# A change to a kernel

A Trainium2 kernel in raw Bass. Each change is traced through the code before it is run; then its result is given, and at the end why.

## The inputs

The reference program's inputs, by name, type and shape:

~~~text
L0_attn_x: float32 [4, 512, 256]
L0_attn_W_q: float32 [256, 256]
L0_attn_W_kv: float32 [256, 256]
L0_attn_W_o: float32 [256, 256]
L0_ffn_router_w: float32 [8, 256]
L0_ffn_w1: float32 [8, 256, 64]
L0_ffn_w2: float32 [8, 64, 256]
L0_ffn_w3: float32 [8, 256, 64]
L1_attn_Wq: float32 [256, 256]
L1_attn_bq: float32 [256]
L1_attn_Wk: float32 [256, 256]
L1_attn_bk: float32 [256]
L1_attn_Wv: float32 [256, 256]
L1_attn_bv: float32 [256]
L1_attn_Wg: float32 [256, 256]
L1_attn_bg: float32 [256]
L1_ffn_gate_w: float32 [256, 8]
L1_ffn_w1: float32 [8, 256, 1024]
L1_ffn_b1: float32 [8, 1024]
L1_ffn_w2: float32 [8, 1024, 256]
L1_ffn_b2: float32 [8, 256]
L1_ffn_wd: float32 [8, 256, 32]
L1_ffn_wu: float32 [8, 32, 256]
L1_ffn_sw1: float32 [256, 1024]
L1_ffn_sb1: float32 [1024]
L1_ffn_sw2: float32 [1024, 256]
L1_ffn_sb2: float32 [256]
L1_ffn_swd: float32 [256, 32]
L1_ffn_swu: float32 [32, 256]
~~~

## The kernel

This version passes the check below. Parts that the changes do not touch are left out, as marked.

~~~python
from contextlib import ExitStack
import numpy as np
import concourse.bass as bass
from concourse import mybir
ALU = mybir.AluOpType
ACT = mybir.ActivationFunctionType
AX = mybir.AxisListType
F32, F16, BF16, U32 = mybir.dt.float32, mybir.dt.float16, mybir.dt.bfloat16, mybir.dt.uint32
P = 128
NSEQ, SEQ, D = 4, 512, 256
T = NSEQ * SEQ
NT = T // P
TPS = SEQ // P
HT = NT // 2
KC = D // P
NH = 16
E = 8
FF0 = 64
C0 = E * FF0 // P
HID = 1024
HC = HID // P
RANK = 32
CAP = int(T * 1.25 / E)
SLOTS = 2 * CAP
ST = SLOTS // P
WS = 64.0
LORA = 3 * RANK
# ... lines 28 to 33 stand in the diff
GATHER = (2, 3, 0, 1)
FINAL = ((8, 12), (0, 4), (4, 8), (12, 14), (14, 16))
# ... lines 36 to 44 left out
    def next(self):
        self.done += 1
        return self.trip * self.per + (self.base + self.done)
def build(nc, a, out):
    ctx = ExitStack()
    with ctx:
        def sb(name, shape, dt):
            return ctx.enter_context(nc.sbuf_tensor(name, shape, dt))
# ... lines 53 to 56 left out
        big = [sb(f"big{k}", [P, NT * D], F32) for k in range(3)]
        toks = [r[:, :].rearrange("p (t d) -> p t d", t=NT) for r in big]
        xn = toks[0]
        aq = toks[0]
        kvn = toks[1]
        ffn = toks[2]
# ... lines 63 to 65 left out
        xTb = ybuf[:, 0:2048].bitcast(BF16).rearrange("p (k t) -> p k t", k=KC)
# ... lines 67 to 71 left out
        ffn0 = hlf[:, 2048:4096].bitcast(BF16).rearrange("p (k f) -> p k f", k=KC)
        ffn0b = hlf[:, 4096:5120].bitcast(BF16).rearrange("p (c d) -> p c d", c=C0)
        hg = [hh[:, 0:C0, 0:SEQ], hlf[:, 0:C0 * SEQ].rearrange("p (c n) -> p c n", c=C0)]
        g3T = hh[:, C0:HC, :].rearrange("p c n -> p (c n)")[0:3 * E, 0:T].bitcast(BF16)
        early = sb("early", [P, 5120], F32)
        natural = early[:, 0:2048].rearrange("p (k f) -> p k f", k=KC)
        wqkv = early[:, 2048:3072].rearrange("p (k f) -> p k f", k=KC)
        woT = early[:, 3072:3584].rearrange("p (k f) -> p k f", k=KC)
        dft = early[:, 3584:4096].rearrange("p (k f) -> p k f", k=KC)
        idft = early[:, 4096:4608].rearrange("p (k f) -> p k f", k=KC)
        w2n = big[1][:, 0:1024].rearrange("p (c d) -> p c d", c=C0)
# ... lines 83 to 90 stand in the diff
        onehot = early[:, :].bitcast(F16).rearrange("p (t k c) -> p t k c", t=NT, k=2)
        xg = [early[:, q * 1280:(q + 1) * 1280].bitcast(F16).rearrange("p (c f) -> p c f", c=ST) for q in range(2)]
        xgT = [early[:, 2560 + q * 1280:3840 + q * 1280].bitcast(F16)
               .rearrange("p (h k n) -> p h k n", h=2, k=KC) for q in range(2)]
        stA = sb("stA", [P, 2048], F32)
        stB = sb("stB", [P, 2048], F32)
        wa1 = sb("wa1", [P, 2, KC, 4 * D], F16)
        work = sb("work", [P, 2560], F32)
        cw = work[:, 0:512].rearrange("p (k d) -> p k d", k=KC)
        sq = [work[:, 512 + q * 512:1024 + q * 512] for q in range(2)]
        zT = [work[:, 1536 + q * 256:1792 + q * 256].rearrange("p (k n) -> p k n", k=KC) for q in range(2)]
        kcp = [work[:, q * 256:(q + 1) * 256] for q in range(2)]
        sig = [work[:, 512 + q * 256:768 + q * 256] for q in range(2)]
        qg = [work[:, 1024 + q * 256:1280 + q * 256] for q in range(TPS)]
        hf = [work[:, q * 512:(q + 1) * 512] for q in range(3)]
# ... lines 106 to 122 stand in the diff
        ident = sb("ident", [P, P], F32)
        ident16 = sb("ident16", [P, P], F16)
# ... lines 125 to 127 left out
        masks = sb("masks", [P, 4], F32)
# ... lines 129 to 132 left out
        sel = sb("sel", [3 * E, C0, P], BF16)
# ... lines 134 to 139 left out
        mx = sb("mx", [P, 2, NT], F32)
        rk = sb("rk", [P, 2, NT], F32)
        gt = sb("gt", [P, 4, NT], F32)
        oh = sb("oh", [P, NT, 2, E], F32)
        lg2, cand, gate, gateb = (ybuf[:, 2048 + k * P:2048 + (k + 1) * P].rearrange("p (t e) -> p t e", t=NT)
                                  for k in range(4))
        g3f = work[:, 2048:2432].rearrange("p (t c e) -> p t c e", t=NT, c=3)
        g3 = sb("g3", [P, NT, 3, E], BF16)
# ... lines 148 to 161 left out
        bank = [ctx.enter_context(nc.psum_tensor(f"bank{k}", [P, 512], F32)) for k in range(8)]
        xs_dram = nc.dram_tensor("xs_rows", (T, 2 * D), F16, kind="Internal").ap()
        y_dram = nc.dram_tensor("y_rows", (E * SLOTS, D), F32, kind="Internal").ap()
        def sem(name):
            return ctx.enter_context(nc.semaphore(name))
# ... lines 167 to 173 left out
        s_stA_in = sem("stA_in")
        s_stB_in = sem("stB_in")
        s_ones_set = sem("ones_set")
# ... lines 177 to 183 stand in the diff
        s_w1_lo = sem("w1_lo")
# ... lines 185 to 197 left out
        s_lg_set = sem("lg_set")
        s_gate_diff = sem("gate_diff")
        s_gate_exp = sem("gate_exp")
        s_gate_parts = sem("gate_parts")
        s_gT_ready = sem("gT_ready")
        s_gT_set = sem("gT_set")
# ... lines 204 to 208 left out
        s_z_ready = sem("z_ready")
        s_zT_ready = sem("zT_ready")
        s_s0_ready = sem("s0_ready")
        s_up_ready = sem("up_ready")
        s_gate_up = sem("gate_up")
        s_exp_ready = sem("exp_ready")
        s_den_ready = sem("den_ready")
        s_recip_ready = sem("recip_ready")
        s_silu0 = sem("silu0")
# ... lines 218 to 237 left out
        s_act_link = sem("act_link")
        s_dve_link = sem("dve_link")
        s_pool_link = sem("pool_link")
# ... lines 241 to 243 left out
        s_cum_ready = sem("cum_ready")
        s_y0_ready = sem("y0_ready")
        s_y_ready = sem("y_ready")
        s_z_made = sem("z_made")
        s_s_set = sem("s_set")
        s_x1_used = sem("x1_used")
        s_x3_rounded = sem("x3_rounded")
        s_y0_set = sem("y0_set")
# ... lines 252 to 258 left out
        s_spectra = sem("spectra")
        s_zT_copied = sem("zT_copied")
        s_hg_ready = sem("hg_ready")
        s_xgT_ready = sem("xgT_ready")
        s_y_stored = [sem(f"y_stored{q}") for q in range(2)]
        free = {
            "cum_ready": 1,
            "y0_ready": 1,
            "y_ready": 1,
            "z_made": 2,
            "s_set": 2,
# ... lines 270 to 291 left out
        def _(sp):
            sp.sem_inc(s_cum_ready, free["cum_ready"])
            sp.sem_inc(s_y0_ready, free["y0_ready"])
            sp.sem_inc(s_y_ready, free["y_ready"])
            sp.sem_inc(s_z_made, free["z_made"])
            sp.sem_inc(s_s_set, free["s_set"])
            sp.sem_inc(s_x1_used, free["x1_used"])
            sp.sem_inc(s_x3_rounded, free["x3_rounded"])
            sp.sem_inc(s_y0_set, free["y0_set"])
# ... lines 301 to 307 left out
            sp.sem_inc(s_spectra, free["spectra"])
            sp.sem_inc(s_zT_copied, free["zT_copied"])
            sp.sem_inc(s_hg_ready, free["hg_ready"])
# ... lines 311 to 322 left out
            sp.dma_start(natural, kp(a["w13_0"])).then_inc(s_ffn0_in, 16)
# ... lines 324 to 329 stand in the diff
            with sp.Fori(0, NSEQ) as b:
                sp.wait_ge(s_rows_lo, b + 1)
                sp.dma_start(xs_dram[bass.ts(b, SEQ), :].rearrange("(j p) d -> p j d", p=P),
                             xsp[:, bass.ts(b, TPS), :, :].rearrange("p j h d -> p j (h d)")).then_inc(s_rows_stored, 16)
            def load(e):
                sp.wait_ge(s_w1_lo, e + 1)
                sp.dma_start(stAv, a["w1"][bass.ts(e, D), :].rearrange("(k p) f -> p k f", p=P)).then_inc(s_stA_in, 16)
# ... lines 337 to 363 left out
        def _(pool):
# ... lines 365 to 369 left out
            g.tensor_scalar(rwf[:, :, :, :], rwf[:, :, :, :], WS, None, ALU.mult).then_inc(s_pool_link, 1)
            pool.wait_ge(s_pool_link, link.next())
# ... lines 372 to 377 stand in the diff
            pool.wait_ge(s_ffn0_in, 32)
            g.tensor_copy(ffn0b, w2n).then_inc(s_prep, 1)
            g.tensor_copy(ffn0, natural).then_inc(s_prep, 1)
            pool.wait_ge(s_small_in, 16 * 8)
            g.tensor_scalar(wuf, wuf, WS, None, ALU.mult).then_inc(s_pool_link, 1)
# ... lines 383 to 403 left out
            with pool.Fori(0, NSEQ) as b:
                link.enter(b, TPS)
                prefix(b, 0)
                for j in range(TPS):
                    pool.wait_ge(s_z_made, b * TPS + (j + 1) + free["z_made"])
                    apart(pool)
                    g.tensor_tensor(zb[:, j, NH:P], zb[:, j, NH:P], zb[:, j, P + NH:D], ALU.subtract).then_inc(s_pool_link, 1)
                    pool.wait_ge(s_pool_link, link.next())
# ... lines 412 to 420 stand in the diff
                for r in range(3):
                    ins = g.tensor_copy(wdh[:, :, k, r * RANK:(r + 1) * RANK], wdf[:, k, :, :])
            ins.then_inc(s_pool_link, 1)
            pool.wait_ge(s_pool_link, link.next())
            for k in range(KC):
                for r in range(3):
# ... lines 427 to 447 stand in the diff
                apart(pool)
                g.tensor_copy(xsp[:, seq, 0, :], xn[:, seq, :]).then_inc(s_rows_hi, 1)
                pool.wait_ge(s_rows_hi, b + 1)
                apart(pool)
                g.tensor_tensor(xsp[:, seq, 1, :], xn[:, seq, :], xsp[:, seq, 0, :], ALU.subtract).then_inc(s_rows_lo, 1)
# ... lines 453 to 509 left out
        def _(pe):
# ... lines 511 to 531 left out
            def cumulate(b, j, layer):
                t = b * TPS + j
                pe.wait_ge((s_spectra, s_kvprod)[layer], t + 1 + (free["spectra"], 0)[layer])
                pe.wait_ge((s_z_made, s_cum_used)[layer], t - 1 + free["z_made"])
                dst = bank[(0, 6)[layer] + j % 2][:, 0:D]
                def tile(k):
                    return kvn[:, bass.ds(k, 1), :].rearrange("p o d -> p (o d)")
                ins = mm(dst, tri[:, :], tile(t), start=True, stop=(j == 0))
                if j == 1:
                    ins = mm(dst, ones[:, :], tile(t - 1), start=False, stop=True)
                elif j > 1:
                    pe.wait_ge(s_pfx_ready, b * 2 + (layer * 2 * NSEQ + j - 1))
                    ins = mm(dst, ones[:, :], pfx[j - 2][:, :], start=False, stop=True)
                ins.then_inc(s_cum_ready, 1)
# ... lines 546 to 566 left out
            with pe.Fori(0, NSEQ) as b:
                for j in range(TPS):
                    t = b * TPS + j
                    pe.wait_ge(s_spectra, t + (1 - TPS) + free["spectra"])
                    for k in range(KC):
                        last = split_mm(bank[4 + j][:, :], tok(t, k, xTh), tok(t, k, xTl),
                                        wp0[:, 0, k, :], wp0[:, 1, k, :], k == 0, k == KC - 1)
# ... lines 574 to 658 stand in the diff
                    t = b * TPS + j
                    pe.wait_ge(s_qg_made, t - 1 + free["qg_made"])
                    for w in range(2):
# ... lines 662 to 664 left out
                        for k in range(KC):
                            last = split_mm(dst, tok(t, k, xTh), tok(t, k, xTl), wa1[:, 0, k, cs], wa1[:, 1, k, cs],
# ... lines 667 to 759 left out
        def _(act):
            link = Links()
            fn = nc.scalar.activation
            def copy(dst, src, **kw):
                return fn(dst, src, ACT.Copy, **kw)
# ... lines 765 to 780 left out
            def deviations(layer, h):
                half = slice(h * HT, (h + 1) * HT)
                act.wait_ge(s_var_ready, 2 * layer + h + 1)
                fn(sd[:, half], var[:, half], ACT.Sqrt).then_inc(s_sd_ready, 1)
# ... lines 785 to 802 left out
            with act.Fori(0, NSEQ) as b:
                for j in range(TPS + 1):
                    if j < TPS:
                        t = b * TPS + j
                        act.wait_ge(s_proj_ready, t + 1)
                        fn(sq[j % 2], bank[4 + j][:, :], ACT.Square).then_inc(s_squares, 1)
                    if j > 0:
# ... lines 810 to 870 stand in the diff
                act.wait_ge(s_stB_in, n * 16 + 16)
                copy(w2p[q][:, 0, :, :].rearrange("p k f -> p (k f)"), stB[:, :], scale=WS).then_inc(s_w2_hi, 1)
            tables("sqrt_and_others")
# ... lines 874 to 878 left out
            def gates(b):
                for j in range(TPS):
                    t = b * TPS + j
                    act.wait_ge(s_kvq_ready, t + 1)
                    act.wait_ge(s_qg_made, t - 1 + free["qg_made"])
                    copy(kcp[j % 2], bank[j % 2][:, 0:D]).then_inc(s_k_copied, 1)
                    fn(sig[j % 2], bank[2 + j % 2][:, D:2 * D], ACT.Sigmoid, scale=1.0 / WS).then_inc(s_sig_ready, 1)
# ... lines 886 to 927 left out
            for t0, t1 in FINAL:
# ... lines 929 to 932 left out
                fn(ffn[:, t0:t1, :], ffn[:, t0:t1, :], ACT.Silu).then_inc(s_silu1, 1)
        @block.vector
        def _(dve):
# ... lines 936 to 941 stand in the diff
                ins.then_inc(s_stats_ready, 1)
            def variances(layer, h):
                half = slice(h * HT, (h + 1) * HT)
                dve.wait_ge(s_stats_ready, layer * NSEQ + (h + 1) * NSEQ // 2)
                for t in range(h * HT, (h + 1) * HT):
                    ins = v.bn_aggr(mv[:, t, :], stt[:, t, :])
# ... lines 948 to 963 left out
            def bcast(m, shape):
                return m.unsqueeze(2).to_broadcast(shape)
# ... lines 966 to 968 left out
            def top2(layer):
                dve.wait_ge(s_lg_set, layer + 1)
                if layer == 0:
                    dve.wait_ge(s_consts_in, 16 * 8)
                rev = rev8[:, :].unsqueeze(1).to_broadcast([P, NT, E])
                for k in range(2):
                    src = lg[:, :, :] if k == 0 else lg2
                    v.reduce_max(mx[:, k, :], src, axis=AX.X).then_inc(s_dve_link, 1)
                    dve.wait_ge(s_dve_link, link.next())
                    v.tensor_tensor(cand, src, bcast(mx[:, k, :], [P, NT, E]), ALU.is_equal).then_inc(s_dve_link, 1)
                    dve.wait_ge(s_dve_link, link.next())
                    v.tensor_tensor(cand, cand, rev, ALU.mult).then_inc(s_dve_link, 1)
                    dve.wait_ge(s_dve_link, link.next())
                    v.reduce_max(rk[:, k, :], cand, axis=AX.X).then_inc(s_dve_link, 1)
                    dve.wait_ge(s_dve_link, link.next())
                    v.tensor_tensor(oh[:, :, k, :], rev, bcast(rk[:, k, :], [P, NT, E]), ALU.is_equal).then_inc(s_dve_link, 1)
                    dve.wait_ge(s_dve_link, link.next())
                    if k == 0:
                        v.scalar_tensor_tensor(lg2, oh[:, :, 0, :], -3.0e38, lg[:, :, :], ALU.mult, ALU.add).then_inc(s_dve_link, 1)
                        dve.wait_ge(s_dve_link, link.next())
# ... lines 989 to 1013 left out
            with dve.Fori(0, NSEQ) as b:
                link.enter(b, TPS)
                for j in range(TPS + 1):
# ... lines 1017 to 1021 left out
                    if j > 0:
                        t = b * TPS + (j - 1)
                        dve.wait_ge(s_norms, t + 1)
                        v.reciprocal(nrm[:, 2, bass.ds(t, 1), :], nrm[:, 1, bass.ds(t, 1), :]).then_inc(s_dve_link, 1)
                        dve.wait_ge(s_dve_link, link.next())
                        for w, dst in ((0, aq), (1, kvn)):
                            r = nrm[:, 2, bass.ds(t, 1), w * NH:(w + 1) * NH].to_broadcast([P, D // NH, NH])
                            ins = v.tensor_tensor(dst[:, bass.ds(t, 1), :].rearrange("p o (k h) -> p (o k) h", h=NH),
                                                  bank[4 + j - 1][:, w * D:(w + 1) * D].rearrange("p (k h) -> p k h", h=NH),
# ... lines 1031 to 1119 stand in the diff
            scales(1, 1)
# ... lines 1121 to 1296 left out
    turn = 2 * np.pi * k * m / n
# ... lines 1298 to 1312 left out
    masks = np.zeros((P, 4), np.float32)
    masks[RANK:2 * RANK, 0] = 1.0
    masks[LORA + 1, 0] = 1.0
    masks[1, 1] = 1.0
    masks[2 * RANK:LORA, 2] = 1.0
    sel = np.zeros((3 * E, C0, P), np.float32)
# ... lines 1319 to 1360 left out
~~~

## The check

Each version is built for the chip and then run in the instruction-level simulator with its race detector on. The run must end, and the outputs must be finite and agree with the reference within bounds. A version can fail by a data race, a semaphore race, a deadlock, NaN or inf, wrong values, a read of memory that it has not written, or a refusal by the build. The simulator fills memory that was never written with NaN and refuses most reads of bytes that still belong to an earlier tile.

## Change 1, to the kernel above

~~~diff
--- before.py
+++ after.py
@@ -28,6 +28,8 @@
 LROWS = LORA + 2
 UNITS = HC + 1
 EPS = 1e-5
+CHUNKS = NSEQ * C0
+LEAD = TPS
 EARLY = 2
 U0, M0 = EARLY * UNITS, EARLY * TPS
 U1, M1 = U0 + 2 * E * UNITS, M0 + E * ST
@@ -83,8 +85,6 @@
         eb16 = early[:, 0:4096].bitcast(BF16).rearrange("p (w c n) -> p w c n", w=4, c=C0)
         x1b, x3b, eb, rb = (eb16[:, w, :, :] for w in range(4))
         lnb = early[:, 4096:5120].rearrange("p (q n) -> p q n", q=2)
-        zb = early[:, 0:1024].rearrange("p (j d) -> p j d", j=TPS)
-        uv = early[:, 1024:2048].rearrange("p (j h d) -> p j h d", j=TPS, h=2)
         nrm = early[:, 2048:3584].rearrange("p (w t h) -> p w t h", w=3, t=NT)
         xsp = early[:, 0:4096].bitcast(F16).rearrange("p (t h d) -> p t h d", t=NT, h=2)
         ygat = [toks[0], early[:, 0:NT * D].rearrange("p (t d) -> p t d", t=NT)]
@@ -106,17 +106,19 @@
         a3 = work[0:LROWS, 1536:1856].bitcast(F16)
         t16 = work[0:LORA, 1856:2112].bitcast(F16)
         tm = work[0:LORA, 2112:2368].bitcast(F16)
+        zb = work[:, 512:1536].rearrange("p (j d) -> p j d", j=TPS)
+        uv = stB[:, 0:1024].rearrange("p (j h d) -> p j h d", j=TPS, h=2)
         wuf = big[2][0:LROWS, 0:2304].rearrange("p (e d) -> p e d", e=E + 1)
         wut = big[2][0:LROWS, 2304:3456].bitcast(F16).rearrange("p (e d) -> p e d", e=E + 1)
         wdf = big[2][:, 3456:4032].rearrange("p (k e r) -> p k e r", k=KC, e=E + 1)
-        abf = big[1][0:2, 1024:2048]
-        abt = big[1][0:2, 2048:2560].bitcast(F16)
         self32 = big[1][0:3 * E, 2560:3072].rearrange("p (c n) -> p c n", c=C0)
         wus = sb("wus", [LROWS, E + 1, D], F16)
         wdh = sb("wdh", [P, E + 1, KC, LORA], F16)
         wdl = sb("wdl", [P, E + 1, KC, LORA], F16)
         b1 = sb("b1", [P, E + 1, HC], F32)
         ab2 = sb("ab2", [2, 4 * D], F16)
+        abf = sb("abf", [P, 4 * D // P], F32)
+        abh = sb("abh", [P, 2, 4 * D // P], F16)
         rwf = sb("rwf", [P, 2, KC, E], F32)
         rwh = sb("rwh", [P, 2, KC, E], F16)
         rwl = sb("rwl", [P, 2, KC, E], F16)
@@ -177,7 +179,10 @@
         s_router_split = sem("router_split")
         s_prep = sem("prep")
         s_wa_split = sem("wa_split")
+        s_wa_hi = sem("wa_hi")
+        s_added = sem("added")
         s_bias_in = sem("bias_in")
+        s_bias_split = sem("bias_split")
         s_ab_set = sem("ab_set")
         s_w1_hi = sem("w1_hi")
         s_w2_hi = sem("w2_hi")
@@ -324,6 +329,11 @@
             stAv = stA[:, :].rearrange("p (k f) -> p k f", k=KC)
             stBv = stB[:, :].rearrange("p (c d) -> p c d", c=HC)
             sp.dma_start(stAv, kp(a["w_attn"])).then_inc(s_stA_in, 16)
+            sp.dma_start(abf[:, :], a["b_attn"].rearrange("o (p j) -> (o p) j", p=P)).then_inc(s_bias_in, 16)
+            sp.wait_ge(s_bias_split, 1)
+            for q in range(2):
+                sp.dma_start(ab2[q:q + 1, :], abh[:, q, :]).then_inc(s_ab_set, 16)
+            sp.wait_ge(s_z_ready, NT)
             sp.dma_start(stBv, kp(a["sw2"])).then_inc(s_stB_in, 16)
             sp.wait_ge(s_wa_split, 1)
             sp.dma_start(stAv, kp(a["sw1"])).then_inc(s_stA_in, 16)
@@ -372,6 +382,12 @@
             g.tensor_copy(rwh[:, :, :, :], rwf[:, :, :, :]).then_inc(s_pool_link, 1)
             pool.wait_ge(s_pool_link, link.next())
             g.tensor_tensor(rwl[:, :, :, :], rwf[:, :, :, :], rwh[:, :, :, :], ALU.subtract).then_inc(s_router_split, 1)
+            pool.wait_ge(s_bias_in, 16)
+            g.tensor_scalar(abf[:, :], abf[:, :], WS, None, ALU.mult).then_inc(s_pool_link, 1)
+            pool.wait_ge(s_pool_link, link.next())
+            g.tensor_copy(abh[:, 0, :], abf[:, :]).then_inc(s_pool_link, 1)
+            pool.wait_ge(s_pool_link, link.next())
+            g.tensor_tensor(abh[:, 1, :], abf[:, :], abh[:, 0, :], ALU.subtract).then_inc(s_bias_split, 1)
             pool.wait_ge(s_consts_in, 8 * 16)
             g.tensor_copy(ident16[:, :], ident[:, :])
             g.tensor_copy(sel[:, :, :], self32)
@@ -412,9 +428,6 @@
                     apart(pool)
                     g.tensor_tensor(zb[:, j, P + NH:D], uv[:, j, 0, NH:P], uv[:, j, 1, NH:P], ALU.add).then_inc(s_z_ready, 1)
             link.leave(NSEQ * TPS)
-            pool.wait_ge(s_cum_ready, NT + free["cum_ready"])
-            for q in range(2):
-                g.dma_start(abf[q:q + 1, :], a["b_attn"]).then_inc(s_bias_in, 16)
             g.tensor_scalar(wdf, wdf, WS, None, ALU.mult).then_inc(s_pool_link, 1)
             pool.wait_ge(s_pool_link, link.next())
             for k in range(KC):
@@ -427,21 +440,12 @@
                     rs = slice(r * RANK, (r + 1) * RANK)
                     ins = g.tensor_tensor(wdl[:, :, k, rs], wdf[:, k, :, :], wdh[:, :, k, rs], ALU.subtract)
             ins.then_inc(s_prep, 1)
-            pool.wait_ge(s_stA_in, 16)
-            g.tensor_scalar(stA[:, :], stA[:, :], WS, None, ALU.mult).then_inc(s_pool_link, 1)
-            pool.wait_ge(s_pool_link, link.next())
-            g.tensor_copy(wa1[:, 0, :, :].rearrange("p k f -> p (k f)"), stA[:, :]).then_inc(s_pool_link, 1)
-            pool.wait_ge(s_pool_link, link.next())
-            g.tensor_tensor(wa1[:, 1, :, :].rearrange("p k f -> p (k f)"), stA[:, :],
-                            wa1[:, 0, :, :].rearrange("p k f -> p (k f)"), ALU.subtract).then_inc(s_wa_split, 1)
-            pool.wait_ge(s_bias_in, 32)
-            g.tensor_scalar(abf, abf, WS, None, ALU.mult).then_inc(s_pool_link, 1)
-            pool.wait_ge(s_pool_link, link.next())
-            g.tensor_copy(abt, abf).then_inc(s_pool_link, 1)
-            pool.wait_ge(s_pool_link, link.next())
-            g.tensor_scalar(abt, abt, masks[0:2, 1:2], None, ALU.mult).then_inc(s_pool_link, 1)
-            pool.wait_ge(s_pool_link, link.next())
-            g.tensor_tensor(ab2[:, :], abf, abt, ALU.subtract).then_inc(s_ab_set, 1)
+            for b in range(NSEQ - 1):
+                seq = slice(b * TPS, (b + 1) * TPS)
+                pool.wait_ge(s_silu0, b + 1)
+                g.tensor_tensor(ffn[:, seq, :], ffn[:, seq, :], s[:, seq, :], ALU.mult).then_inc(s_pool_link, 1)
+                pool.wait_ge(s_pool_link, link.next())
+                g.tensor_tensor(x[:, seq, :], x[:, seq, :], ffn[:, seq, :], ALU.add).then_inc(s_added, 1)
             with pool.Fori(0, NSEQ) as b:
                 seq = bass.ts(b, TPS)
                 pool.wait_ge(s_xn_ready, b * TPS + (NT + TPS))
@@ -574,85 +578,85 @@
                     last.then_inc(s_proj_ready, 1)
             pe.wait_ge(s_spectra, NT + free["spectra"])
             pe.wait_ge(s_lg_set, 1)
-            with pe.Fori(0, NSEQ) as b:
-                def turn(j):
-                    t = b * TPS + j
-                    pe.wait_ge(s_z_ready, t + 1)
-                    pe.wait_ge(s_zT_copied, t - 1 + free["zT_copied"])
-                    for k in range(KC):
-                        last = nc.tensor.transpose(bank[2 + j % 2][:, k * P:(k + 1) * P],
-                                                   zb[:, j, k * P:(k + 1) * P], ident[:, :])
-                    last.then_inc(s_zT_ready, 1)
-                def project(j):
-                    t = b * TPS + j
-                    pe.wait_ge(s_zT_copied, t + 1 + free["zT_copied"])
-                    pe.wait_ge(s_s_set, t - 1 + free["s_set"])
-                    for k in range(KC):
-                        last = mm(bank[4 + j % 2][:, 0:D], zT[j % 2][:, k, :], cw[:, k, :],
-                                  start=(k == 0), stop=(k == KC - 1))
-                    last.then_inc(s_s0_ready, 1)
-                cumulate(b, 0, 0)
-                cumulate(b, 1, 0)
-                turn(0)
-                cumulate(b, 2, 0)
-                turn(1)
-                project(0)
-                cumulate(b, 3, 0)
-                turn(2)
-                project(1)
-                turn(3)
-                project(2)
-                project(3)
-            pe.wait_ge(s_s_set, NT + free["s_set"])
-            pe.wait_ge(s_zT_copied, NT + free["zT_copied"])
-            pe.wait_ge(s_gate_parts, 1)
-            for t in range(NT):
-                last = nc.tensor.transpose(bank[t // TPS][0:3 * E, (t % TPS) * P:(t % TPS + 1) * P],
-                                           g3f[:, t, :, :].rearrange("p c e -> p (c e)"), ident[:, :])
-            last.then_inc(s_gT_ready, 1)
-            pe.wait_ge(s_gT_set, TPS)
-            pe.wait_ge(s_prep, 2)
+            def turn(t):
+                pe.wait_ge(s_z_ready, t + 1)
+                pe.wait_ge(s_zT_copied, t + free["zT_copied"])
+                for k in range(KC):
+                    last = nc.tensor.transpose(bank[2][:, k * P:(k + 1) * P], zb[:, t % TPS, k * P:(k + 1) * P], ident[:, :])
+                last.then_inc(s_zT_ready, 1)
+            def project(t):
+                pe.wait_ge(s_zT_copied, t + 1 + free["zT_copied"])
+                pe.wait_ge(s_s_set, t + free["s_set"])
+                for k in range(KC):
+                    last = mm(bank[3][:, 0:D], zT[t % 2][:, k, :], cw[:, k, :], start=(k == 0), stop=(k == KC - 1))
+                last.then_inc(s_s0_ready, 1)
+            def turn_gates():
+                pe.wait_ge(s_gate_parts, 1)
+                for b in range(NSEQ):
+                    if b > 1:
+                        pe.wait_ge(s_gT_set, b - 1)
+                    for j in range(TPS):
+                        last = nc.tensor.transpose(bank[6 + b % 2][0:3 * E, j * P:(j + 1) * P],
+                                                   g3f[:, b * TPS + j, :, :].rearrange("p c e -> p (c e)"), ident[:, :])
+                    last.then_inc(s_gT_ready, 1)
+                pe.wait_ge(s_gT_set, NSEQ)
             def up(n):
                 b, c = divmod(n, C0)
                 cols = slice(b * SEQ, (b + 1) * SEQ)
-                pe.wait_ge(s_x1_used, n - 1 + free["x1_used"])
+                pe.wait_ge(s_x1_used, n + free["x1_used"])
                 for k in range(KC):
-                    mm(bank[n % 2][:, :], ffn0[:, k, c * P:(c + 1) * P], xTb[:, k, cols], start=(k == 0), stop=(k == KC - 1))
-                pe.wait_ge(s_x3_rounded, n - 1 + free["x3_rounded"])
+                    mm(bank[4][:, :], ffn0[:, k, c * P:(c + 1) * P], xTb[:, k, cols], start=(k == 0), stop=(k == KC - 1))
+                pe.wait_ge(s_x3_rounded, n + free["x3_rounded"])
                 for k in range(KC):
-                    last = mm(bank[2 + n % 2][:, :], ffn0[:, k, E * FF0 + c * P:E * FF0 + (c + 1) * P], xTb[:, k, cols],
+                    last = mm(bank[5][:, :], ffn0[:, k, E * FF0 + c * P:E * FF0 + (c + 1) * P], xTb[:, k, cols],
                               start=(k == 0), stop=(k == KC - 1))
                 last.then_inc(s_up_ready, 1)
             def gate_up(n):
                 b, c = divmod(n, C0)
-                pe.wait_ge(s_hg_ready, n - 1 + free["hg_ready"])
-                mm(bank[4 + n % 2][:, :], sel[:, c, :], g3T[:, b * SEQ:(b + 1) * SEQ], start=True, stop=True).then_inc(s_gate_up, 1)
-            def down(b):
+                pe.wait_ge(s_hg_ready, n + free["hg_ready"])
+                mm(bank[6][:, :], sel[:, c, :], g3T[:, b * SEQ:(b + 1) * SEQ], start=True, stop=True).then_inc(s_gate_up, 1)
+            def down(b, h):
+                last_half = (b, h) == (NSEQ - 1, 1)
                 pe.wait_ge(s_hg_ready, b * C0 + C0 + free["hg_ready"])
-                for h in range(2):
-                    pe.wait_ge(s_y0_set, b * 2 + (h - 1) + free["y0_set"])
-                    for j in (2 * h, 2 * h + 1):
-                        for c in range(C0):
-                            last = mm(bank[6 + h][:, (j % 2) * D:(j % 2 + 1) * D], hg[b % 2][:, c, j * P:(j + 1) * P],
-                                      ffn0b[:, c, :], start=(c == 0), stop=(c == C0 - 1))
-                    last.then_inc(s_y0_ready, 1)
-            for n in range(NSEQ * C0 + 1):
-                if n < NSEQ * C0:
+                if not last_half:
+                    pe.wait_ge(s_y0_set, b * 2 + h + free["y0_set"])
+                for j in (2 * h, 2 * h + 1):
+                    for c in range(C0):
+                        last = mm(bank[6 if last_half else 7][:, (j % 2) * D:(j % 2 + 1) * D],
+                                  hg[b % 2][:, c, j * P:(j + 1) * P], ffn0b[:, c, :], start=(c == 0), stop=(c == C0 - 1))
+                last.then_inc(s_y0_ready, 1)
+            pe.wait_ge(s_spectra, NT + free["spectra"])
+            pe.wait_ge(s_lg_set, 1)
+            pe.wait_ge(s_prep, 2)
+            for i in range(CHUNKS + LEAD + 1):
+                n = i - LEAD
+                if 0 <= n < CHUNKS:
                     up(n)
-                if n > 0:
+                if i < NT:
+                    cumulate(i // TPS, i % TPS, 0)
+                if 1 <= i <= NT:
+                    turn(i - 1)
+                if 2 <= i <= NT + 1:
+                    project(i - 2)
+                if n == 0:
+                    turn_gates()
+                if 0 < n:
                     gate_up(n - 1)
-                if n >= C0 + 2 and n % C0 == 2:
-                    down(n // C0 - 1)
-            down(NSEQ - 1)
+                if n >= C0 + 2 and n % C0 in (2, 3):
+                    down(n // C0 - 1, n % C0 - 2)
+            for h in range(2):
+                down(NSEQ - 1, h)
             pe.wait_ge(s_hg_ready, NT + free["hg_ready"])
             pe.wait_ge(s_x3_rounded, NT + free["x3_rounded"])
             pe.wait_ge(s_x1_used, NT + free["x1_used"])
+            pe.wait_ge(s_zT_copied, NT + free["zT_copied"])
+            pe.wait_ge(s_s_set, NT + free["s_set"])
             for h in range(2):
                 transpose_xn(1, h)
             pe.wait_ge(s_xT_lo, 2 * NT + free["xT_lo"])
             router(1, 4)
             pe.wait_ge(s_wa_split, 1)
-            pe.wait_ge(s_ab_set, 1)
+            pe.wait_ge(s_ab_set, 32)
             pe.wait_ge(s_y0_set, 2 * NSEQ + free["y0_set"])
             def sequence1(b):
                 def project1(j):
@@ -810,61 +814,71 @@
                         t = b * TPS + (j - 1)
                         act.wait_ge(s_sumsq, t + 1)
                         fn(nrm[:, 1, bass.ds(t, 1), :], nrm[:, 0, bass.ds(t, 1), :], ACT.Sqrt).then_inc(s_norms, 1)
-            def spectra_out(b):
-                for j in range(TPS + 1):
-                    if j < TPS:
-                        t = b * TPS + j
-                        act.wait_ge(s_zT_ready, t + 1)
-                        act.wait_ge(s_s_set, t - 1 + free["s_set"])
-                        copy(zT[j % 2], bank[2 + j % 2][:, 0:D].rearrange("p (k n) -> p k n", k=KC)).then_inc(s_zT_copied, 1)
-                    if j > 0:
-                        t = b * TPS + (j - 1)
-                        act.wait_ge(s_s0_ready, t + 1)
-                        copy(s[:, bass.ds(t, 1), :].rearrange("p o d -> p (o d)"), bank[4 + (j - 1) % 2][:, 0:D]).then_inc(s_s_set, 1)
-            spectra_out(0)
+            def turned_z(t):
+                act.wait_ge(s_zT_ready, t + 1)
+                act.wait_ge(s_s_set, t - 1 + free["s_set"])
+                copy(zT[t % 2], bank[2][:, 0:D].rearrange("p (k n) -> p k n", k=KC)).then_inc(s_zT_copied, 1)
+            def attention_out(t):
+                act.wait_ge(s_s0_ready, t + 1)
+                copy(s[:, t, :], bank[3][:, 0:D]).then_inc(s_s_set, 1)
+            def round_and_exp(n):
+                c = n % C0
+                act.wait_ge(s_up_ready, n + 1)
+                act.wait_ge(s_hg_ready, n - 3 + free["hg_ready"])
+                copy(x3b[:, c, :], bank[5][:, :]).then_inc(s_x3_rounded, 1)
+                act.wait_ge(s_x1_used, n + 1 + free["x1_used"])
+                fn(eb[:, c, :], x1b[:, c, :], ACT.Exp, scale=-1.0).then_inc(s_exp_ready, 1)
+            def reciprocal(n):
+                c = n % C0
+                act.wait_ge(s_den_ready, n + 1)
+                fn(lnb[:, c % 2, :], eb[:, c, :], ACT.Ln).then_inc(s_act_link, 1)
+                act.wait_ge(s_act_link, link.next())
+                fn(rb[:, c, :], lnb[:, c % 2, :], ACT.Exp, scale=-1.0).then_inc(s_recip_ready, 1)
+            def ffn_out(b, h, f):
+                act.wait_ge(s_y0_ready, b * 2 + (h + 1) + free["y0_ready"])
+                fn(ffn[:, b * TPS + 2 * h:b * TPS + 2 * h + 2, :],
+                   bank[6 if (b, h) == (NSEQ - 1, 1) else 7][:, :].rearrange("p (t d) -> p t d", t=2), f).then_inc(s_y0_set, 1)
+            def silu0(b):
+                seq = ffn[:, b * TPS:(b + 1) * TPS, :]
+                fn(seq, seq, ACT.Silu).then_inc(s_silu0, 1)
             tables("natural_log_exp_and_others")
-            act.wait_ge(s_gate_diff, 1)
-            fn(gt[:, 1, :], gt[:, 0, :], ACT.Exp, scale=1.0 / WS).then_inc(s_gate_exp, 1)
-            with act.Fori(1, NSEQ) as b:
-                spectra_out(b)
-            act.wait_ge(s_gT_ready, 1)
-            for b in range(NSEQ):
-                copy(g3T[:, b * SEQ:(b + 1) * SEQ], bank[b][0:3 * E, :]).then_inc(s_gT_set, 1)
-            for n in range(NSEQ * C0 + 4):
-                if n < NSEQ * C0:
-                    c = n % C0
-                    act.wait_ge(s_up_ready, n + 1)
-                    act.wait_ge(s_hg_ready, n - 3 + free["hg_ready"])
-                    copy(x3b[:, c, :], bank[2 + n % 2][:, :]).then_inc(s_x3_rounded, 1)
-                    act.wait_ge(s_x1_used, n + 1 + free["x1_used"])
-                    fn(eb[:, c, :], x1b[:, c, :], ACT.Exp, scale=-1.0).then_inc(s_exp_ready, 1)
-                if 0 < n <= NSEQ * C0:
-                    c = (n - 1) % C0
-                    act.wait_ge(s_den_ready, n)
-                    fn(lnb[:, c % 2, :], eb[:, c, :], ACT.Ln).then_inc(s_act_link, 1)
-                    act.wait_ge(s_act_link, link.next())
-                    fn(rb[:, c, :], lnb[:, c % 2, :], ACT.Exp, scale=-1.0).then_inc(s_recip_ready, 1)
-                if n >= C0 + 3 and n % C0 == 3:
-                    b = n // C0 - 1
-                    if b == NSEQ - 1:
-                        tables("sqrt_and_others")
-                        deviations(1, 0)
-                    if b == 0:
-                        act.wait_ge(s_prep, 3)
-                    if b == NSEQ - 1:
-                        act.wait_ge(s_prep, 4)
-                    if b % 2 == 1:
-                        tables("silu_and_others")
-                        act.wait_ge(s_y0_set, 2 * b + free["y0_set"])
-                        seq = ffn[:, (b - 1) * TPS:b * TPS, :]
-                        fn(seq, seq, ACT.Silu).then_inc(s_silu0, 1)
-                    for h in range(2):
-                        act.wait_ge(s_y0_ready, b * 2 + (h + 1) + free["y0_ready"])
-                        ins = fn(ffn[:, b * TPS + 2 * h:b * TPS + 2 * h + 2, :],
-                                 bank[6 + h][:, :].rearrange("p (t d) -> p t d", t=2), ACT.Silu if b % 2 else ACT.Copy)
-                        ins.then_inc(s_y0_set, 1)
-                    if b == 1:
-                        tables("natural_log_exp_and_others")
+            for i in range(CHUNKS + LEAD + 1):
+                n = i - LEAD
+                if 0 <= n < CHUNKS:
+                    round_and_exp(n)
+                if 1 <= i <= NT:
+                    turned_z(i - 1)
+                if 2 <= i <= NT + 1:
+                    attention_out(i - 2)
+                if i == 1:
+                    act.wait_ge(s_gate_diff, 1)
+                    fn(gt[:, 1, :], gt[:, 0, :], ACT.Exp, scale=1.0 / WS).then_inc(s_gate_exp, 1)
+                    act.wait_ge(s_stA_in, 16)
+                    copy(wa1[:, 0, :, :].rearrange("p k f -> p (k f)"), stA[:, :], scale=WS).then_inc(s_wa_hi, 1)
+                if n == 0:
+                    for b in range(NSEQ):
+                        act.wait_ge(s_gT_ready, b + 1)
+                        copy(g3T[:, b * SEQ:(b + 1) * SEQ], bank[6 + b % 2][0:3 * E, :]).then_inc(s_gT_set, 1)
+                if 0 < n:
+                    reciprocal(n - 1)
+                if n == C0 + 2:
+                    act.wait_ge(s_prep, 3)
+                if n >= C0 + 2 and n % C0 in (2, 3):
+                    ffn_out(n // C0 - 1, n % C0 - 2, ACT.Copy)
+                if n == 2 * C0 + 3:
+                    tables("silu_and_others")
+                    act.wait_ge(s_y0_set, 4 + free["y0_set"])
+                    silu0(0)
+                    silu0(1)
+                    tables("natural_log_exp_and_others")
+            tables("sqrt_and_others")
+            deviations(1, 0)
+            act.wait_ge(s_prep, 4)
+            tables("silu_and_others")
+            act.wait_ge(s_y0_set, 2 * (NSEQ - 1) + free["y0_set"])
+            silu0(2)
+            for h in range(2):
+                ffn_out(NSEQ - 1, h, ACT.Silu)
             def split_high(n, q):
                 act.wait_ge(s_stA_in, n * 16 + 32)
                 copy(w1p[q][:, 0, :, :].rearrange("p k f -> p (k f)"), stA[:, :], scale=WS).then_inc(s_w1_hi, 1)
@@ -936,6 +950,8 @@
             link = Links()
             v = nc.vector
             def statistics(b, layer):
+                if layer == 1 and b < NSEQ - 1:
+                    dve.wait_ge(s_added, b + 1)
                 for j in range(TPS):
                     ins = v.bn_stats(stt[:, bass.ds(b * TPS + j, 1), :].rearrange("p o c -> p (o c)"),
                                      x[:, bass.ds(b * TPS + j, 1), :].rearrange("p o d -> p (o d)"))
@@ -1031,89 +1047,92 @@
                                                   r, ALU.mult)
                         ins.then_inc(s_spectra, 1)
             link.leave(NT)
-            def products(b):
-                for j in range(TPS):
-                    t = b * TPS + j
-                    dve.wait_ge(s_cum_ready, t + 1 + free["cum_ready"])
-                    dve.wait_ge(s_zT_copied, t - 3 + free["zT_copied"])
-                    cum = bank[j % 2]
-                    q = aq[:, bass.ds(t, 1), :].rearrange("p o d -> p (o d)")
-                    v.tensor_tensor(uv[:, j, 0, :], q[:, 0:P], cum[:, P:D], ALU.mult)
-                    v.tensor_tensor(uv[:, j, 1, :], q[:, P:D], cum[:, 0:P], ALU.mult)
-                    v.tensor_tensor(zb[:, j, :], q, cum[:, 0:D], ALU.mult).then_inc(s_z_made, 1)
+            def products(t):
+                j = t % TPS
+                dve.wait_ge(s_cum_ready, t + 1 + free["cum_ready"])
+                dve.wait_ge(s_zT_copied, t - 3 + free["zT_copied"])
+                cum = bank[j % 2]
+                v.tensor_tensor(uv[:, j, 0, :], aq[:, t, 0:P], cum[:, P:D], ALU.mult)
+                v.tensor_tensor(uv[:, j, 1, :], aq[:, t, P:D], cum[:, 0:P], ALU.mult)
+                v.tensor_tensor(zb[:, j, :], aq[:, t, :], cum[:, 0:D], ALU.mult).then_inc(s_z_made, 1)
+            def gates():
+                dve.wait_ge(s_gate_exp, 1)
+                v.tensor_scalar(gt[:, 2, :], gt[:, 1, :], 1.0, None, ALU.add).then_inc(s_dve_link, 1)
+                dve.wait_ge(s_dve_link, link.next())
+                v.reciprocal(gt[:, 2, :], gt[:, 2, :]).then_inc(s_dve_link, 1)
+                dve.wait_ge(s_dve_link, link.next())
+                v.tensor_tensor(gt[:, 3, :], gt[:, 1, :], gt[:, 2, :], ALU.mult).then_inc(s_dve_link, 1)
+                dve.wait_ge(s_dve_link, link.next())
+                v.tensor_tensor(gate, oh[:, :, 0, :], bcast(gt[:, 2, :], [P, NT, E]), ALU.mult)
+                v.tensor_tensor(gateb, oh[:, :, 1, :], bcast(gt[:, 3, :], [P, NT, E]), ALU.mult).then_inc(s_dve_link, 1)
+                dve.wait_ge(s_dve_link, link.next())
+                v.tensor_tensor(gate, gate, gateb, ALU.add).then_inc(s_dve_link, 1)
+                dve.wait_ge(s_dve_link, link.next())
+                for c in range(3):
+                    v.tensor_copy(g3[:, :, c, :], gate).then_inc(s_dve_link, 1)
+                    dve.wait_ge(s_dve_link, link.next())
+                    ins = v.tensor_copy(g3f[:, :, c, :], g3[:, :, c, :])
+                    if c < 2:
+                        ins.then_inc(s_dve_link, 1)
+                        dve.wait_ge(s_dve_link, link.next())
+                        v.tensor_tensor(gate, gate, g3f[:, :, c, :], ALU.subtract).then_inc(s_dve_link, 1)
+                        dve.wait_ge(s_dve_link, link.next())
+                ins.then_inc(s_gate_parts, 1)
+            def round_x1(n):
+                dve.wait_ge(s_up_ready, n + 1)
+                v.tensor_copy(x1b[:, n % C0, :], bank[4][:, :]).then_inc(s_x1_used, 1)
+            def denominator(n):
+                c = n % C0
+                dve.wait_ge(s_exp_ready, n + 1)
+                v.tensor_scalar(eb[:, c, :], eb[:, c, :], 1.0e18, 1.0, ALU.min, ALU.add).then_inc(s_den_ready, 1)
+            def gated(n):
+                b, c = divmod(n, C0)
+                dve.wait_ge(s_recip_ready, n + 1)
+                v.tensor_tensor(x1b[:, c, :], x1b[:, c, :], rb[:, c, :], ALU.mult).then_inc(s_dve_link, 1)
+                dve.wait_ge(s_dve_link, link.next())
+                v.tensor_tensor(x3b[:, c, :], x1b[:, c, :], x3b[:, c, :], ALU.mult).then_inc(s_dve_link, 1)
+                dve.wait_ge(s_dve_link, link.next())
+                if c == 0:
+                    dve.wait_ge(s_y0_ready, max(b - 1, 0) * 2 + free["y0_ready"])
+                dve.wait_ge(s_gate_up, n + 1)
+                v.tensor_tensor(hg[b % 2][:, c, :], x3b[:, c, :], bank[6][:, :], ALU.mult).then_inc(s_hg_ready, 1)
             dve.wait_ge(s_prep, 2)
-            products(0)
-            top2(0)
-            v.tensor_tensor(gt[:, 0, :], mx[:, 1, :], mx[:, 0, :], ALU.subtract).then_inc(s_gate_diff, 1)
-            products(1)
-            dve.wait_ge(s_gate_exp, 1)
-            v.tensor_scalar(gt[:, 2, :], gt[:, 1, :], 1.0, None, ALU.add).then_inc(s_dve_link, 1)
-            dve.wait_ge(s_dve_link, link.next())
-            v.reciprocal(gt[:, 2, :], gt[:, 2, :]).then_inc(s_dve_link, 1)
-            dve.wait_ge(s_dve_link, link.next())
-            v.tensor_tensor(gt[:, 3, :], gt[:, 1, :], gt[:, 2, :], ALU.mult).then_inc(s_dve_link, 1)
-            dve.wait_ge(s_dve_link, link.next())
-            v.tensor_tensor(gate, oh[:, :, 0, :], bcast(gt[:, 2, :], [P, NT, E]), ALU.mult)
-            v.tensor_tensor(gateb, oh[:, :, 1, :], bcast(gt[:, 3, :], [P, NT, E]), ALU.mult).then_inc(s_dve_link, 1)
-            dve.wait_ge(s_dve_link, link.next())
-            v.tensor_tensor(gate, gate, gateb, ALU.add).then_inc(s_dve_link, 1)
-            dve.wait_ge(s_dve_link, link.next())
-            for c in range(3):
-                v.tensor_copy(g3[:, :, c, :], gate).then_inc(s_dve_link, 1)
-                dve.wait_ge(s_dve_link, link.next())
-                ins = v.tensor_copy(g3f[:, :, c, :], g3[:, :, c, :])
-                if c < 2:
-                    ins.then_inc(s_dve_link, 1)
-                    dve.wait_ge(s_dve_link, link.next())
-                    v.tensor_tensor(gate, gate, g3f[:, :, c, :], ALU.subtract).then_inc(s_dve_link, 1)
-                    dve.wait_ge(s_dve_link, link.next())
-            ins.then_inc(s_gate_parts, 1)
-            with dve.Fori(2, NSEQ) as b:
-                products(b)
-            dve.wait_ge(s_s0_ready, NT)
-            def add_layer(b):
-                seq = slice(b * TPS, (b + 1) * TPS)
-                if b % 2 == 0:
-                    dve.wait_ge(s_silu0, b // 2 + 1)
-                else:
-                    dve.wait_ge(s_y0_set, 2 * (b + 1) + free["y0_set"])
-                v.tensor_tensor(ffn[:, seq, :], ffn[:, seq, :], s[:, seq, :], ALU.mult).then_inc(s_dve_link, 1)
-                dve.wait_ge(s_dve_link, link.next())
-                v.tensor_tensor(x[:, seq, :], x[:, seq, :], ffn[:, seq, :], ALU.add).then_inc(s_dve_link, 1)
-                dve.wait_ge(s_dve_link, link.next())
-            for n in range(NSEQ * C0 + 2):
-                if n < NSEQ * C0:
-                    dve.wait_ge(s_up_ready, n + 1)
-                    v.tensor_copy(x1b[:, n % C0, :], bank[n % 2][:, :]).then_inc(s_x1_used, 1)
-                if 0 < n <= NSEQ * C0:
-                    c = (n - 1) % C0
-                    dve.wait_ge(s_exp_ready, n)
-                    v.tensor_scalar(eb[:, c, :], eb[:, c, :], 1.0e18, 1.0, ALU.min, ALU.add).then_inc(s_den_ready, 1)
+            for i in range(CHUNKS + LEAD + 2):
+                n = i - LEAD
+                if 0 <= n < CHUNKS:
+                    round_x1(n)
                 if n > 1:
-                    b, c = divmod(n - 2, C0)
-                    dve.wait_ge(s_recip_ready, n - 1)
-                    v.tensor_tensor(x1b[:, c, :], x1b[:, c, :], rb[:, c, :], ALU.mult).then_inc(s_dve_link, 1)
-                    dve.wait_ge(s_dve_link, link.next())
-                    v.tensor_tensor(x3b[:, c, :], x1b[:, c, :], x3b[:, c, :], ALU.mult).then_inc(s_dve_link, 1)
-                    dve.wait_ge(s_dve_link, link.next())
-                    if c == 0:
-                        dve.wait_ge(s_y0_ready, max(b - 1, 0) * 2 + free["y0_ready"])
-                    dve.wait_ge(s_gate_up, n - 1)
-                    v.tensor_tensor(hg[b % 2][:, c, :], x3b[:, c, :], bank[4 + n % 2][:, :], ALU.mult).then_inc(s_hg_ready, 1)
-                if n in (3 * C0 + 1, 3 * C0 + 3):
-                    add_layer((n - 3 * C0) // 2)
-                if n in (3 * C0 + 2, 3 * C0 + 4):
-                    statistics((n - 3 * C0) // 2 - 1, 1)
+                    gated(n - 2)
+                if 0 < n <= CHUNKS:
+                    denominator(n - 1)
+                if i < NT:
+                    products(i)
+                if i == 0:
+                    top2(0)
+                    v.tensor_tensor(gt[:, 0, :], mx[:, 1, :], mx[:, 0, :], ALU.subtract).then_inc(s_gate_diff, 1)
+                if i == 2:
+                    gates()
+                if i == 3:
+                    dve.wait_ge(s_wa_hi, 1)
+                    v.scalar_tensor_tensor(wa1[:, 1, :, :].rearrange("p k f -> p (k f)"), stA[:, :], WS,
+                                           wa1[:, 0, :, :].rearrange("p k f -> p (k f)"),
+                                           ALU.mult, ALU.subtract).then_inc(s_wa_split, 1)
+                if n in (3 * C0 + 3, 3 * C0 + 5):
+                    statistics((n - 3 * C0 - 3) // 2, 1)
             variances(1, 0)
             scales(1, 0)
             for t in range(HT):
                 normalise(t)
-            add_layer(2)
-            statistics(2, 1)
+            seq = slice((NSEQ - 1) * TPS, NT)
+            dve.wait_ge(s_y0_set, 2 * NSEQ + free["y0_set"])
+            v.tensor_tensor(ffn[:, seq, :], ffn[:, seq, :], s[:, seq, :], ALU.mult).then_inc(s_dve_link, 1)
+            dve.wait_ge(s_dve_link, link.next())
+            v.tensor_tensor(x[:, seq, :], x[:, seq, :], ffn[:, seq, :], ALU.add).then_inc(s_dve_link, 1)
             for t in range(TPS):
                 low(1, t)
-            add_layer(3)
+            dve.wait_ge(s_dve_link, link.next())
             statistics(3, 1)
+            statistics(2, 1)
             variances(1, 1)
             for t in range(TPS, HT):
                 low(1, t)
~~~

### Trace

1. Hunks in order.
 - New constants CHUNKS=16 and LEAD=4.
 - `zb` moves to work[512:1536], and `uv` moves to stB[0:1024].
 - The bias gets its own buffers `abf` [128,8] and `abh` [128,2,8].
 - New semaphores: wa_hi, added, bias_split.
 - SP loads the bias, rewrites ab2 by two DMAs, and holds the stB load until z_ready 16.
 - Pool splits the bias early, drops the wa1 split, and gains ffn*s and x+ffn for b=0..2.
 - PE merges z and FFN into one loop of 21 trips. Banks: 0/1 cumulate, 2 turn, 3 project, 4/5 up, 6 gate, 7 down (6 for the last half).
 - ACT and DVE loops are merged likewise. ACT makes the high part of wa1 and DVE makes the low part.
 - The tail adds only sequence 3 on DVE.

2. `zb` in work. It covers sq[0] and sq[1]; cw is 0:512, zT 1536:2048, g3f 2048:2432, so nothing live overlaps. Does products(0) write over a square still being read? DVE passed `dve.wait_ge(s_norms, t + 1)` for all 16 tokens. Each norm follows `act.wait_ge(s_sumsq, t + 1)`, so the squares are consumed. Closed.

3. `uv` in stB. Pool's add is the last reader and increments z_ready. SP has `sp.wait_ge(s_z_ready, NT)` before the sw2 load. The reuse of slot j at t=4 waits zT_copied 1+free, and that copy follows turn(0), which waited z_ready 1. The same chain protects `zb`. Closed for both.

4. Early region. x1b is 0:1024, x3b 1024:2048, eb 2048:3072, rb 3072:4096, lnb 4096:5120. These are first written at i=4, while z is still running. With zb and uv gone, the old tenants are nrm (2048:3584) and the initial weights. PE waits `s_spectra, NT` before up(0), so nrm is finished, and prep 2 covers `natural`. The remaining weights precede cw and projection. Closed.

5. Single banks.
 - turn(t) waits zT_copied t+free, so copy t-1 of bank 2 is done.
 - project(t) waits s_set t+free, for bank 3.
 - up(n) waits x1_used and x3_rounded at n+free, for banks 4 and 5.
 - gate_up(n) waits hg_ready n+free, for bank 6.
 - cumulate keeps t-1+2 over two banks: at t=2 it needs z_made 3, meaning products(0) is done.
 No bank has two engines on it unordered.

6. Banks 6 and 7 at n=0. turn_gates writes 6, 7, then 6 after gT_set 1, then 7 after gT_set 2, and finally waits 4. ACT copies on gT_ready b+1. gate_up(0) comes at i=5, after that wait. down(3,1) uses bank 6 without a y0_set wait. It first waits hg_ready 16+free, so gated(15) has read bank 6; down(3,0) uses bank 7 with y0_set 6+free. Closed.

7. Deadlock trial, first trips.
 - i=0: cumulate(0), products(0), top2, gate_diff.
 - i=1: cumulate(1), turn(0); ACT turned_z(0), then gate_exp, then wa_hi.
 - i=2: DVE products(2), then gates needs gate_exp from ACT i=1.
 - i=3: DVE needs wa_hi, also from ACT i=1.
 - i=4: PE up(0), cumulate(4), turn(3), project(2), turn_gates. project(2) needs zT_copied 3, made by ACT at i=3.
 - ACT i=4: round_and_exp(0) needs x1_used from DVE's first instruction at i=4. DVE left i=3 without needing ACT past i=1.
 No cycle.

8. Middle trip i=10, n=6.
 - PE: up(6), cumulate(10), turn(9), project(8), gate_up(5), down(0,0). gate_up(5) needs gated(4), done by DVE at n=6 after round_x1(6), which needs only up(6).
 - gated(4) needs gate_up(4) (PE n=5) and reciprocal(4) (ACT n=5). down(0,0) needs gated(3), from n=5.
 - down(0,1) at n=7 needs y0_set 1, from ACT at n=6.
 - ACT waits prep 3 here. Could Pool reach it only after its z loop, which needs products(15)? The loop's later wdl block is one increment; two come from ffn0. wuf scaling starts before the loop, but its finish lies in left-out lines 383-403. The old waits (3 before tokens 0-3, 4 before 12-15, where wdf 3456:4032 lies) fit prep 3 being wus and prep 4 wdl. The printed lines raise no cycle.

9. Last trips.
 - PE and ACT end at i=20 (n=16), doing gate_up(15) and reciprocal(15). DVE ends at i=21 (n=17), doing gated(15). down(3,*) follows.
 - gated(8) waits y0_ready 2+free (down(0) at n=6,7). gated(12) waits 4+free (down(1) at n=10,11). The hg buffers are safe.
 - x3b slot reuse: ACT waits hg_ready n-3+free, meaning gated(n-4) is done. reciprocal(n) comes after round_and_exp(n+1) except for n=15; there round_and_exp(15) already waited for gated(11), which read rb slot 3. Safe.

10. Moved adds. At n=11 ACT has issued 4 ffn halves, waits y0_set 4+free, and runs silu0(0), silu0(1). s for tokens 0..7 was written by attention_out earlier on ACT, whose queue the Trainium skill describes as strict FIFO, and the silu increment comes later. silu0(2) waits y0_set 6+free, outside the loop. Pool waits silu0 b+1, joins its two ops by pool_link, and increments added. DVE statistics(0), (1) at n=15, 17 wait added 1, 2. ACT's deviations(1,0) needs var_ready 3, which needs these two only, not silu0(2). No cycle.

11. wuf/wdf under ffn. ffn_out(0..2) covers 0:3072 after prep 3. ffn_out(3) covers 3072:4096 after prep 4. Closed.

12. Tail. DVE waits y0_set 8+free, multiplies, waits link, adds x with a link increment, runs low(1,t), then `dve.wait_ge(s_dve_link, link.next())` and statistics(3,1). The skill's warning on same-engine read-after-write is met by that wait. Would low take a link number itself? Its body is left out; its completions elsewhere appear as s_xT_lo, and nothing printed shows a link. statistics(2,1) waits added 3. variances(1,1) needs stats 8, met in either order.

13. wa1. ACT writes f16(64·stA) after stA_in 16. DVE writes stA·64 minus the high part after wa_hi. Multiplying by 64 is exact, so values match the old ones. SP reloads stA only after wa_split, which follows both reads. Closed.

14. Bias. abf[p,j] is b[8p+j]. The DMA from [128,8] to [1,1024] keeps row order if the builder accepts equal element counts; the printed lines do not decide that. The old mask gave row 0 the rounded value and row 1 the remainder, as abh does. Two DMAs add 16 each and PE waits the full 32, which the skill requires. SP's bias_split wait needs the bias load issued before it and, through Pool's earlier wait, router_in 32. Pool's dropped cum_ready wait guarded a write into kvn that no longer exists.

15. PE tail into transpose_xn: waits hg_ready, x3, x1, zT_copied and s_set at 16+free, covering banks 2 to 6. Banks 0/1 are covered, since products(15) precedes the last gated. Bank 7 and bank 6's last read stay with y0_set, awaited before sequence1; the old code held the same two banks there. Growth is 64 bytes a partition.

16. Weighing: no certain fault. The riskiest new access is FFN scratch in early, and bank 4, beginning while z runs; the relocation of zb/uv and PE's s_spectra wait close it. Residual risks are the reshaping DMA, unseen low and the unseen place of prep 3. Forecast: the version passes.

Verdict before the run: it passes the check (chance of passing: 80 in 100).

### Result

The version passed the check.

## Why change 1 passed

A near version deadlocked:

~~~text
DeadlockException: Deadlock detected!
simulate(): machine quiescent with 28 timeline(s) still parked — deadlock:
  core 0 I-1036: parked on SemWait { wait: SyncWait { sync_type: semaphore, id: 137, ant_name: Some("gT_set"), wait_mode: sem_ge_imm, wait_value: Some(1), wait_reg: None }, receive_overhead_ns: 29 }
  core 0 I-297: parked on SemWait { wait: SyncWait { sync_type: semaphore, id: 185, ant_name: Some("z_made"), wait_mode: sem_ge_reg, wait_value: None, wait_reg: Some("Pool_tmp_294") }, receive_overhead_ns: 8 }
[cut]
~~~

From that version to this one (the hunks that bear on the fault; 12 others are left out):

~~~diff
--- before.py
+++ after.py
@@ -636,4 +637,6 @@
                 if 1 <= i <= NT:
                     turn(i - 1)
+                if 2 <= i <= NT + 1:
+                    project(i - 2)
                 if n == 0:
                     turn_gates()
@@ -642,6 +645,4 @@
                 if n >= C0 + 2 and n % C0 in (2, 3):
                     down(n // C0 - 1, n % C0 - 2)
-                if 2 <= i <= NT + 1:
-                    project(i - 2)
             for h in range(2):
                 down(NSEQ - 1, h)
~~~

The likeliest place for a break is trip i=4, where n=0 adds `turn_gates()` to the z pipeline. PE runs turn(3), then project(2), then `turn_gates()`. ACT runs turned_z(3), then attention_out(2), which waits s0_ready 3, and only then the g3T copies that increment gT_set. Because `project(i - 2)` stands before `if n == 0: turn_gates()`, s0_ready 3 arrives without any gate copy. project(2) itself needs zT_copied 3+free and s_set 2+free, both made by ACT at i=3.

The near version had `project(i - 2)` at the end of the trip. Its PE would pass b=0 and b=1 of `turn_gates()` and stop at b=2 on `pe.wait_ge(s_gT_set, b - 1)`, value 1. The message shows I-1036 parked on exactly gT_set 1. ACT would wait at attention_out(2) for s0_ready 3, which lay behind that wait: a cycle. ACT's own wait is in the cut part, so that half is likely rather than shown. The Pool wait on z_made is downstream.

The rule comes from the code: each engine passes its waits in program order, so the two orders must not cross. Many other lines differ too, but none of them is needed for this cycle.

On a chip. No chip run of this version is shown, and a pass in the simulator leaves that open.

The trace in hindsight. The forecast was right. Step 7 decided it: it lists "project(2), turn_gates" in the right order and traces project(2) to ACT's i=3. It never sets attention_out(2), which precedes the gT_set copies, against that order, so the decisive pair is only half closed.

Step 4 is false in "These are first written at i=4": that holds for x1b, x3b and eb, but rb and lnb are first written by reciprocal(0) at n=1, i=5. Its conclusion stands.

Step 8 (place of prep 3), step 12 (body of low) and step 15 (banks of transpose_xn) rested on left-out lines. Step 14 left the bias DMA's shape open; the pass settles that the builder takes it, and that the first three doubts do no harm in the simulator.

To carry over. When two pipelines are merged into one loop on several engines, take the trip where a one-off block enters and compare its place among the waits on each engine: a producer that the other engine awaits before serving the block must be issued before the first wait in the block that needs that service, or the other engine must serve the block before it awaits that producer.
